# A change to a kernel

A Trainium2 kernel in Tile for eight cores. Each change is traced through the code before it is run; then its result is given, and at the end why.

## The inputs

From the reference program:

~~~python
kernel_name = 'mk_conv_attn_hybrid_d2_conv_nchw512_r2_f0da52'
~~~

The reference program's inputs, by name, type and shape, before any split over the cores:

~~~text
x: bfloat16 [16, 256, 32, 32]
L0_conv_norm_w: bfloat16 [256]
L0_conv_norm_b: bfloat16 [256]
L0_conv_qkv_w: bfloat16 [768, 256]
L0_conv_qkv_b: bfloat16 [768]
L0_conv_proj_w: bfloat16 [256, 256]
L0_conv_proj_b: bfloat16 [256]
L1_ffn_weight: bfloat16 [256, 256]
L1_ffn_bias: bfloat16 [256]
~~~

## The kernel

This version passes the check below.

~~~python
import concourse.bass as bass
import concourse.tile as tile
from concourse import mybir
from concourse.libnrt import PhysicalAddress, get_dma_mask_from_physical, logical_to_physical_core_id
from concourse.masks import make_identity
F32 = mybir.dt.float32
BF16 = mybir.dt.bfloat16
AF = mybir.ActivationFunctionType
OP = mybir.AluOpType
AX = mybir.AxisListType
ET = mybir.EngineType
N_IMG = 2
T = 1024
NT = 8
CHUNKS = [[(6, 2), (4, 2), (2, 2), (0, 2)], [(6, 2), (4, 2), (2, 2), (0, 2)]]
CHUNK_OF = [{i: c for c, (i0, n) in enumerate(ch) for i in range(i0, i0 + n)} for ch in CHUNKS]
LAST = (1, 3)
PARTS = [[[((0, 1), c)] for c in range(4)], [[((0, 1), 4)], [((0, 1), 5)], [((0, 1), 6)], [((0,), 7), ((1,), 8)]]]
VW = 260
HB = 2
REC_MIN, REC_MAX = 1e-15, 1e10
def input_shard_spec():
    return {"x": (("core_a", "core_b", "hbm"), None, None, None)}
def kernel(tc, ins, outs):
    nc = tc.nc
    x = ins["x"]
    out = outs[0].rearrange("(r b) (h p) y z -> b h p r (y z)", p=128, b=N_IMG)
    groups = [list(range(8))]
    with (
        tc.sbuf_pool(name="const", bufs=1) as cp,
        tc.sbuf_pool(name="img", bufs=2) as ip,
        tc.sbuf_pool(name="work", bufs=2) as wp,
        tc.sbuf_pool(name="small", bufs=6) as sp,
        tc.psum_pool(name="ps_s", bufs=2) as ps_s,
        tc.psum_pool(name="ps_a", bufs=2) as ps_a,
        tc.psum_pool(name="ps_m", bufs=2) as ps_m,
    ):
        nc.scalar.preload_act_table_set("natural_log_exp_and_others")
        X = [ip.tile([128, 2, T], BF16, name="X") for _ in range(N_IMG)]
        def load_x(b, h, eng):
            eng.dma_start(out=X[b][:, h, :], in_=x[b].rearrange("(h p) y z -> h p (y z)", p=128)[h])
        load_x(0, 0, nc.sync)
        load_x(0, 1, nc.scalar)
        wqkv = cp.tile([128, 6, 256], BF16, name="wqkv")
        nc.sync.dma_start(out=wqkv[:], in_=ins["L0_conv_qkv_w"].rearrange("(k p) c -> p k c", p=128))
        vrow = cp.tile([12, 128], BF16, name="vrow")
        nc.sync.dma_start(out=vrow[0:2, :], in_=ins["L0_conv_norm_w"].rearrange("(k p) -> k p", p=128))
        nc.sync.dma_start(out=vrow[2:4, :], in_=ins["L0_conv_norm_b"].rearrange("(k p) -> k p", p=128))
        nc.sync.dma_start(out=vrow[4:10, :], in_=ins["L0_conv_qkv_b"].rearrange("(k p) -> k p", p=128))
        nc.sync.dma_start(out=vrow[10:12, :], in_=ins["L1_ffn_bias"].rearrange("(k p) -> k p", p=128))
        wproj = cp.tile([128, 2, 256], BF16, name="wproj")
        nc.sync.dma_start(out=wproj[:], in_=ins["L0_conv_proj_w"].rearrange("(k p) c -> p k c", p=128))
        bp_row = cp.tile([1, 256], BF16, name="bp_row")
        nc.sync.dma_start(out=bp_row[:], in_=ins["L0_conv_proj_b"].rearrange("(o c) -> o c", o=1))
        load_x(1, 0, nc.sync)
        load_x(1, 1, nc.sync)
        wffn = cp.tile([128, 2, 256], BF16, name="wffn")
        nc.sync.dma_start(out=wffn[:], in_=ins["L1_ffn_weight"].rearrange("(k p) c -> p k c", p=128))
        wt = wp.tile([128, T], BF16, name="sq")
        nc.vector.memset(wt[:, 0:512], 0.0)
        ident = cp.tile([128, 128], BF16, name="ident")
        make_identity(nc, ident[:])
        gmat, gmat2 = [cp.tile([128, 128], F32, name=f"gmat{h}") for h in range(2)]
        for t, v in ((gmat, 1.0 / 32), (gmat2, 1.0 / 64)):
            nc.gpsimd.memset(t[:], 0.0)
            for g in range(4):
                nc.gpsimd.memset(t[32 * g:32 * g + 32, 32 * g:32 * g + 32], v)
        onesm = cp.tile([128, 128], F32, name="onesm")
        nc.gpsimd.memset(onesm[:], 1.0 / 65536)
        ones_bf = cp.tile([128, 128], BF16, name="ones_bf")
        nc.gpsimd.memset(ones_bf[:], 1.0)
        ones_f = cp.tile([128, 1], F32, name="ones_f")
        nc.gpsimd.memset(ones_f[:], 1.0)
        eps5 = cp.tile([128, 1], F32, name="eps5")
        nc.gpsimd.memset(eps5[:], 1e-5)
        tiny = cp.tile([128, 1], F32, name="tiny")
        nc.gpsimd.memset(tiny[:], 1e-30)
        neg1 = cp.tile([128, 1], F32, name="neg1")
        nc.gpsimd.memset(neg1[:], -1.0)
        V, TN = [], []
        for b in range(N_IMG):
            V.append([cp.tile([128, VW], BF16, name=f"V{b}{j}") for j in range(NT)])
            TN.append([cp.tile([128, VW], BF16, name=f"TN{b}{j}") for j in range(NT)])
            for j in range(NT):
                nc.gpsimd.memset(V[b][j][:, 256:257], 1.0)
                nc.gpsimd.memset(TN[b][j][:, 256:257], 1.0)
        OB = [[cp.tile([128, 2, n * 128], BF16, name=f"ob{b}{c}") for c, (_, n) in enumerate(CHUNKS[b])]
              for b in range(N_IMG)]
        flags = cp.tile([1, 2], mybir.dt.int32, name="flags")
        stage = [[cp.tile([128, 7, 2 * n * 128], BF16, name=f"stage{b}{c}") for c, (_, n) in enumerate(CHUNKS[b])]
                 for b in range(N_IMG)]
        stages = [t[:] for row in stage for t in row]
        def load_vecs():
            pv = ps_s.tile([128, 12], BF16, name="s")
            nc.tensor.transpose(pv[:], vrow[:], ident[0:12, 0:12])
            vf = cp.tile([128, 12], F32, name="vf")
            nc.vector.tensor_copy(out=vf[:], in_=pv[:])
            vecs = cp.tile([128, 12], BF16, name="vecs")
            nc.vector.tensor_copy(out=vecs[:], in_=pv[:])
            return vf, vecs
        A = cp.tile([128, 2, 256], BF16, name="A")
        wpT = cp.tile([128, 2, 256], BF16, name="wpT")
        wvp = cp.tile([128, 2, 256], BF16, name="wvp")
        bvb = cp.tile([128, 2, 128], BF16, name="bvb")
        def weights_qk():
            pm = ps_m.tile([128, 2, 256], F32, name="m")
            for hc in range(2):
                for k in range(2):
                    nc.tensor.matmul(pm[:, hc, :], lhsT=wqkv[:, k, hc * 128:hc * 128 + 128],
                                     rhs=wqkv[:, 2 + k, :], start=k == 0, stop=k == 1)
            return pm
        def weights_pt():
            pt = ps_s.tile([128, 2, 256], BF16, name="s")
            for a in range(2):
                for k in range(2):
                    nc.tensor.transpose(pt[:, k, a * 128:a * 128 + 128],
                                        wproj[:, a, k * 128:k * 128 + 128], ident[:])
            nc.vector.tensor_copy(out=wpT[:], in_=pt[:])
        def weights_vp():
            pm = ps_m.tile([128, 2, 256], F32, name="m")
            for hc in range(2):
                for k in range(2):
                    nc.tensor.matmul(pm[:, hc, :], lhsT=wqkv[:, 4 + k, hc * 128:hc * 128 + 128],
                                     rhs=wpT[:, k, :], start=k == 0, stop=k == 1)
            return pm
        def weights_bv():
            for k in range(2):
                nc.vector.tensor_scalar(bvb[:, k, :], ones_bf[:], vf[:, 8 + k:9 + k], None, OP.mult)
        pw = ps_s.tile([128, T], F32, name="s")
        def warm(n):
            for _ in range(n):
                nc.tensor.matmul(pw[:, 0:512], lhsT=wt[:, 0:128], rhs=wt[:, 0:512], start=True, stop=True)
        tot = cp.tile([128, 2], F32, name="tot")
        def weights_ffn_sums():
            junk = wp.tile([128, T], BF16, name="sq")
            w = wffn[:].rearrange("p k c -> p (k c)")
            nc.scalar.activation(junk[:, 0:512], w, AF.Copy, accum_out=tot[:, 0:1])
            nc.scalar.activation(junk[:, 0:512], w, AF.Abs, accum_out=tot[:, 1:2])
        def weights_ffn():
            pm = ps_m.tile([128, 2], F32, name="m")
            nc.tensor.matmul(pm[:], lhsT=onesm[:], rhs=tot[:], start=True, stop=True)
            mg = cp.tile([128, 2], F32, name="mg")
            nc.vector.tensor_copy(out=mg[:], in_=pm[:])
            gt = wp.tile([128, 2, 256], BF16, name="z")
            lt = wp.tile([128, 2, 256], BF16, name="z")
            sg = cp.tile([128, 2, 256], BF16, name="sg")
            nc.gpsimd.tensor_scalar(gt[:], wffn[:], mg[:, 0:1], 0.0, OP.subtract, OP.is_gt)
            nc.gpsimd.tensor_scalar(lt[:], wffn[:], mg[:, 0:1], 0.0, OP.subtract, OP.is_lt)
            nc.gpsimd.tensor_tensor(sg[:], gt[:], lt[:], OP.subtract)
            g7 = cp.tile([128, 1], F32, name="g7")
            nc.vector.tensor_scalar(g7[:], mg[:, 1:2], 7.0, None, OP.mult)
            qb = cp.tile([128, 2], F32, name="qb")
            nc.vector.tensor_scalar(qb[:], vf[:, 10:12], 7.0, 192.0, OP.mult, OP.add)
            return sg, g7, qb
        def gn_stats(b, parts, mv):
            st = {}
            for h, w in parts:
                st[h] = sp.tile([128, w // 512, 6], F32, name="gst")
                for i in range(w // 512):
                    nc.vector.bn_stats(out=st[h][:, i, :], in_=X[b][:, h, i * 512:i * 512 + 512])
            for h, _ in parts:
                nc.vector.bn_aggr(out=mv[:, h, :], in_=st[h][:])
            for h, _ in parts:
                nc.vector.scalar_tensor_tensor(mv[:, h, 1:2], mv[:, h, 0:1], mv[:, h, 0:1], mv[:, h, 1:2],
                                               OP.mult, OP.add)
        def gn_rest(b):
            acc = sp.tile([128, 2], F32, name="gacc")
            junk = wp.tile([128, T], BF16, name="sq")
            xr = X[b][:, 1, 512:T]
            nc.scalar.activation(junk[:, 0:512], xr, AF.Copy, scale=1.0 / 512, accum_out=acc[:, 0:1])
            nc.scalar.activation(junk[:, 0:512], xr, AF.Square, scale=512.0 ** -0.5, accum_out=acc[:, 1:2])
            return acc
        def gn_var(im, mv, pg=None):
            nw, nb = vf[:, 0:2], vf[:, 2:4]
            if pg is None:
                pg = ps_m.tile([128, 4], F32, name="m")
                nc.tensor.matmul(pg[:], lhsT=gmat[:], rhs=mv[:].rearrange("p h a -> p (h a)"), start=True, stop=True)
            else:
                nc.tensor.matmul(pg[:, 2:4], lhsT=gmat2[:], rhs=mv[:, 1, :], start=False, stop=True)
                nc.tensor.matmul(pg[:, 0:2], lhsT=gmat[:], rhs=mv[:, 0, :], start=True, stop=True)
            pv = pg[:].rearrange("p (h a) -> p a h", h=2)
            msq = sp.tile([128, 2], F32, name="gmsq")
            nc.scalar.activation(msq[:], pv[:, 0, :], AF.Square)
            im.va = sp.tile([128, 2], F32, name="gva")
            nc.vector.scalar_tensor_tensor(im.va[:], msq[:], -1.0, pv[:, 1, :], OP.mult, OP.add)
            nc.vector.tensor_scalar(im.va[:], im.va[:], 0.0, 1e-5, OP.max, OP.add)
            im.nmw = sp.tile([128, 2], F32, name="gnmw")
            nc.vector.scalar_tensor_tensor(im.nmw[:], pv[:, 0, :], -1.0, nw, OP.mult, OP.mult)
        def gn_coef(im):
            nw, nb = vf[:, 0:2], vf[:, 2:4]
            rs = sp.tile([128, 2], F32, name="grs")
            nc.scalar.activation(rs[:], im.va[:], AF.Ln)
            nc.scalar.activation(rs[:], rs[:], AF.Exp, scale=-0.5)
            im.As = ip.tile([128, 2, 256], BF16, name="As")
            im.t = ip.tile([128, 2], F32, name="gt_")
            im.tb = ip.tile([128, 2], BF16, name="gtb")
            im.s = ip.tile([128, 2], F32, name="gs")
            for h in range(2):
                nc.vector.tensor_scalar(im.As[:, h, :], A[:, h, :], rs[:, h:h + 1], nw[:, h:h + 1], OP.mult, OP.mult)
                if h == 0:
                    for k in range(2):
                        nc.vector.scalar_tensor_tensor(im.tb[:, k:k + 1], im.nmw[:, k:k + 1], rs[:, k:k + 1],
                                                       nb[:, k:k + 1], OP.mult, OP.add)
            nc.vector.tensor_tensor(im.s[:], rs[:], nw, OP.mult)
            for k in range(2):
                nc.vector.scalar_tensor_tensor(im.t[:, k:k + 1], im.nmw[:, k:k + 1], rs[:, k:k + 1],
                                               nb[:, k:k + 1], OP.mult, OP.add)
        def transpose_x(im, j):
            pt = ps_a.tile([128, 2, 256], BF16, name="a")
            for q in range(2):
                for h in range(2):
                    nc.tensor.transpose(pt[:, q, h * 128:h * 128 + 128],
                                        X[im.b][:, h, (j + q) * 128:(j + q) * 128 + 128], ident[:])
            nc.scalar.activation(im.t1[:, j:j + 2, :], pt[:], AF.Copy)
        class Image:
            pass
        def attn1_init(im):
            im.Wv = ip.tile([128, 2, 256], BF16, name="Wv")
            im.gb = ip.tile([128, 2], F32, name="gb")
            im.Gs = [ip.tile([128, T], BF16, name=f"Gs{k}") for k in range(2)]
            im.rec = ip.tile([128, NT], F32, name="rec1")
            im.t1 = ip.tile([128, NT, 256], F32, name="t1")
            im.mv = ip.tile([128, NT, 2], F32, name="mv1")
            im.uT = ip.tile([128, 2, T], BF16, name="uT")
            im.E1, im.E2, im.lt, im.dg = [], {}, {}, {}
        def attn1_g(im):
            for n in range(2):
                pg0 = ps_s.tile([128, 512], F32, name="s")
                pg1 = ps_a.tile([128, 512], F32, name="a")
                for k in range(2):
                    for hc in range(2):
                        nc.tensor.matmul((pg1 if hc else pg0)[:], lhsT=im.As[:, k, hc * 128:hc * 128 + 128],
                                         rhs=X[im.b][:, k, n * 512:n * 512 + 512], start=k == 0, stop=k == 1)
                    if n == 0 and k == 0:
                        pk = ps_m.tile([128, 2], F32, name="m")
                        for hc in range(2):
                            o = pk[:, hc:hc + 1]
                            for j in range(2):
                                nc.tensor.matmul(o, lhsT=wqkv[:, 2 + j, hc * 128:hc * 128 + 128],
                                                 rhs=vecs[:, 4 + j:5 + j], start=j == 0, stop=False)
                            for j in range(2):
                                nc.tensor.matmul(o, lhsT=A[:, j, hc * 128:hc * 128 + 128],
                                                 rhs=im.tb[:, j:j + 1], start=False, stop=j == 1)
                        nc.vector.tensor_tensor(im.gb[:], pk[:], im.s[:], OP.mult)
                cs = slice(n * 512, n * 512 + 512)
                nc.scalar.activation(im.Gs[0][:, cs], pg0[:], AF.Identity, bias=im.gb[:, 0:1], scale=im.s[:, 0:1])
                nc.vector.tensor_scalar(im.Gs[1][:, cs], pg1[:], im.s[:, 1:2], im.gb[:, 1:2], OP.mult, OP.add)
        def attn1_const(im):
            t = im.t
            for h in range(2):
                nc.vector.tensor_scalar(im.Wv[:, h, :], wvp[:, h, :], im.s[:, h:h + 1], None, OP.mult)
            tbb = ip.tile([128, 2, 128], BF16, name="tbb")
            for k in range(2):
                nc.vector.tensor_scalar(tbb[:, k, :], ones_bf[:], t[:, k:k + 1], None, OP.mult)
            pc = ps_m.tile([128, 256], F32, name="m")
            for k in range(2):
                nc.tensor.matmul(pc[:], lhsT=tbb[:, k, :], rhs=wvp[:, k, :], start=k == 0, stop=False)
            for k in range(2):
                nc.tensor.matmul(pc[:], lhsT=bvb[:, k, :], rhs=wpT[:, k, :], start=False, stop=False)
            nc.tensor.matmul(pc[:], lhsT=ones_bf[0:1, :], rhs=bp_row[:], start=False, stop=True)
            im.crow = ip.tile([128, 256], F32, name="crow")
            nc.vector.tensor_copy(out=im.crow[:], in_=pc[:])
        def attn1_s(im, j):
            b = im.b
            ps = ps_s.tile([128, T], F32, name="s")
            order = [(k, n) for n in range(2) for k in range(2)] if j == 0 else [(k, n) for k in range(2) for n in range(2)]
            for k, n in order:
                nc.tensor.matmul(ps[:, n * 512:n * 512 + 512], lhsT=X[b][:, k, j * 128:j * 128 + 128],
                                 rhs=im.Gs[k][:, n * 512:n * 512 + 512], start=k == 0, stop=k == 1)
            e = ip.tile([128, T], BF16, name=f"E{j}")
            nc.scalar.activation(e[:], ps[:], AF.Exp, scale=1.0 / 16)
            im.E1.append(e)
        def attn1_v(im, j):
            b = im.b
            pv = ps_a.tile([128, 512], F32, name="a")
            for k in range(2):
                nc.tensor.matmul(pv[:, 0:256], lhsT=X[b][:, k, j * 128:j * 128 + 128], rhs=im.Wv[:, k, :],
                                 start=k == 0, stop=k == 1)
            nc.vector.tensor_tensor(V[b][j][:, 0:256], pv[:, 0:256], im.crow[:], OP.add)
        def attn1_av(im, i, lhs=None):
            b = im.b
            pa = ps_a.tile([128, 512], F32, name="a")
            for j in range(NT):
                l = im.E1[j][:, i * 128:i * 128 + 128] if lhs is None else lhs[:, j * 128:j * 128 + 128]
                nc.tensor.matmul(pa[:, 0:257], lhsT=l, rhs=V[b][j][:, 0:257], start=j == 0, stop=j == NT - 1)
            nc.vector.reciprocal(im.rec[:, i:i + 1], pa[:, 256:257])
            nc.vector.scalar_tensor_tensor(im.t1[:, i, :], pa[:, 0:256], im.rec[:, i:i + 1], im.t1[:, i, :],
                                           OP.mult, OP.add)
            bs = sp.tile([128, 6], F32, name="bs")
            nc.vector.bn_stats(out=bs[:], in_=im.t1[:, i, :])
            nc.vector.bn_aggr(out=im.mv[:, i, :], in_=bs[:])
            if i % HB == HB - 1:
                ln1_vec(im, i - HB + 1)
        def attn1_check(im):
            lo = sp.tile([128, NT], F32, name="lo")
            okm = sp.tile([128, 1], F32, name="okm")
            nc.vector.tensor_scalar(lo[:], im.rec[:], REC_MIN, None, OP.is_ge)
            nc.vector.scalar_tensor_tensor(lo[:], im.rec[:], REC_MAX, lo[:], OP.is_le, OP.mult)
            nc.vector.tensor_reduce(out=okm[:], in_=lo[:], axis=AX.X, op=OP.min)
            pf = ps_m.tile([1, 1], F32, name="m")
            nc.tensor.matmul(pf[:], lhsT=okm[:], rhs=ones_f[:], start=True, stop=True)
            nc.vector.tensor_copy(out=flags[:, im.b:im.b + 1], in_=pf[:])
        def attn1_exact(im):
            b = im.b
            for j in range(0, NT, 2):
                transpose_x(im, j)
            for i in range(NT):
                ps = ps_s.tile([128, T], F32, name="s")
                for k in range(2):
                    for n in range(2):
                        nc.tensor.matmul(ps[:, n * 512:n * 512 + 512], lhsT=im.Gs[k][:, i * 128:i * 128 + 128],
                                         rhs=X[b][:, k, n * 512:n * 512 + 512], start=k == 0, stop=k == 1)
                mx = sp.tile([128, 1], F32, name="mx")
                nc.vector.tensor_reduce(out=mx[:], in_=ps[:], axis=AX.X, op=OP.max)
                nc.vector.tensor_scalar(mx[:], mx[:], -1.0 / 16, None, OP.mult)
                e = wp.tile([128, T], BF16, name="sq")
                nc.scalar.activation(e[:], ps[:], AF.Exp, bias=mx[:], scale=1.0 / 16)
                pt = ps_m.tile([128, T], BF16, name="m")
                for j in range(NT):
                    nc.tensor.transpose(pt[:, j * 128:j * 128 + 128], e[:, j * 128:j * 128 + 128], ident[:])
                et = wp.tile([128, T], BF16, name="sq")
                nc.vector.tensor_copy(out=et[:], in_=pt[:])
                attn1_av(im, i, et)
                if i % HB == HB - 1:
                    ln1_u(im, i - HB + 1)
                    attn2_s(im, i - 1)
                    attn2_s(im, i)
        def ln1_vec(im, i0):
            b, mv = im.b, im.mv
            va = mv[:, i0:i0 + HB, 1]
            ro = sp.tile([128, 2 * HB], F32, name="ro")
            nc.scalar.activation(ro[:, 0:HB], va, AF.Ln, bias=eps5[:])
            nc.scalar.activation(ro[:, HB:], va, AF.Ln, bias=tiny[:], scale=256.0)
            nc.scalar.activation(ro[:, 0:HB], ro[:, 0:HB], AF.Exp, scale=-0.5)
            nc.scalar.activation(ro[:, HB:], ro[:, HB:], AF.Exp, scale=-0.5)
            den = sp.tile([128, HB], F32, name="den")
            nc.vector.scalar_tensor_tensor(den[:], ro[:, HB:], 1e-12, ro[:, 0:HB], OP.mult, OP.add)
            nc.vector.reciprocal(den[:], den[:])
            im.dg[i0] = []
            for q in range(HB):
                i = i0 + q
                nc.vector.tensor_scalar(TN[b][i][:, 0:256], im.t1[:, i, :], mv[:, i, 0:1], ro[:, q:q + 1],
                                        OP.subtract, OP.mult)
                d = wp.tile([128, 128], BF16, name="dg", bufs=4)
                nc.vector.tensor_scalar(d[:], ident[:], ro[:, HB + q:HB + q + 1], den[:, q:q + 1], OP.mult, OP.mult)
                im.dg[i0].append(d)
        def ln1_u(im, i0):
            pu = ps_m.tile([128, 2, HB * 128], F32, name="m")
            for q in range(HB):
                for hc in range(2):
                    nc.tensor.matmul(pu[:, hc, q * 128:q * 128 + 128], lhsT=TN[im.b][i0 + q][:, hc * 128:hc * 128 + 128],
                                     rhs=im.dg[i0][q][:], start=True, stop=True)
            nc.scalar.activation(im.uT[:, :, i0 * 128:i0 * 128 + HB * 128], pu[:], AF.Copy)
        def attn2_s(im, i):
            uT = im.uT
            w = i * 128 + 128
            ps = ps_s.tile([128, T], F32, name="s")
            for k in range(2):
                for lo in range(0, w, 512):
                    hi = min(lo + 512, w)
                    nc.tensor.matmul(ps[:, lo:hi], lhsT=uT[:, k, i * 128:w], rhs=uT[:, k, lo:hi],
                                     start=k == 0, stop=k == 1)
            sq = wp.tile([128, T], BF16, name="sq")
            nc.scalar.activation(sq[:, 0:w], ps[:, 0:w], AF.Square)
            if im.b == 0:
                im.E2[i] = ip.tile([128, w], BF16, name=f"F{i}", bufs=1)
            else:
                im.E2[i] = ip.tile([128, T], BF16, name=f"E{i}")
            nc.scalar.activation(im.E2[i][:, 0:w], sq[:, 0:w], AF.Exp, bias=neg1[:])
        def attn2_t(im, i):
            if i <= 0:
                return
            w = i * 128
            pt = (ps_s.tile([128, T], BF16, name="s") if im.b else ps_m.tile([128, T], BF16, name="m"))
            for j in range(i):
                nc.tensor.transpose(pt[:, j * 128:j * 128 + 128], im.E2[i][:, j * 128:j * 128 + 128], ident[:])
            im.lt[i] = wp.tile([128, (NT - 1) * 128], BF16, name="LT")
            if im.b == 0:
                nc.vector.tensor_copy(out=im.lt[i][:, 0:w], in_=pt[:, 0:w])
            else:
                nc.scalar.activation(im.lt[i][:, 0:w], pt[:, 0:w], AF.Copy)
        def attn2_av(im, i):
            b, c0 = im.b, i * 128
            pa = ps_a.tile([128, 512], F32, name="a")
            for n, j in enumerate([*range(i, NT), *range(i)]):
                lhs = im.E2[j][:, c0:c0 + 128] if j >= i else im.lt[i][:, j * 128:j * 128 + 128]
                nc.tensor.matmul(pa[:, 0:257], lhsT=lhs, rhs=TN[b][j][:, 0:257], start=n == 0, stop=n == NT - 1)
            c = CHUNK_OF[b][i]
            i0, n = CHUNKS[b][c]
            q = i - i0
            if c not in im.t3:
                im.t3[c] = wp.tile([128, 2, 256], BF16, name="t3")
                im.mv2[c] = sp.tile([128, n, 2], F32, name="mv2")
            t3, mv = im.t3[c], im.mv2[c]
            rec = sp.tile([128, 1], F32, name="rec2")
            nc.vector.reciprocal(rec[:], pa[:, 256:257])
            nc.vector.scalar_tensor_tensor(t3[:, q, :], pa[:, 0:256], rec[:], im.t1[:, i, :], OP.mult, OP.add)
            bs = sp.tile([128, 6], F32, name="bs")
            nc.vector.bn_stats(out=bs[:], in_=t3[:, q, :])
            nc.vector.bn_aggr(out=mv[:, q, :], in_=bs[:])
            last = (b, c) == LAST
            if last or q == 0:
                qs = range(q, q + 1) if last else range(n)
                r2 = sp.tile([128, 2], F32, name="r2")
                nc.scalar.activation(r2[:, 0:len(qs)], mv[:, qs[0]:qs[-1] + 1, 1], AF.Ln, bias=eps5[:])
                nc.scalar.activation(r2[:, 0:len(qs)], r2[:, 0:len(qs)], AF.Exp, scale=-0.5)
                if c not in im.z:
                    im.z[c] = wp.tile([128, 2, 256], BF16, name="z")
                for q in qs:
                    nc.vector.tensor_scalar(im.z[c][:, q, :], t3[:, q, :], mv[:, q, 0:1], r2[:, q - qs[0]:q - qs[0] + 1],
                                            OP.subtract, OP.mult)
        def ffn_t(im, c):
            n = CHUNKS[im.b][c][1]
            pz = ps_m.tile([128, 2, 2, n * 128], BF16, name="m")
            zT = wp.tile([128, 2, 256], BF16, name="zT")
            tT = wp.tile([128, 2, 256], F32, name="tT")
            im.zT[c], im.tT[c] = zT, tT
            def transposes(src, w, q):
                for h in range(2):
                    nc.tensor.transpose(pz[:, w, h, q * 128:q * 128 + 128], src[:, q, h * 128:h * 128 + 128], ident[:])
            def copies(lo, hi):
                nc.scalar.activation(zT[:, :, lo:hi], pz[:, 0, :, lo:hi], AF.Copy)
                nc.scalar.activation(tT[:, :, lo:hi], pz[:, 1, :, lo:hi], AF.Copy, bias=-192.0 / 7)
            if (im.b, c) == LAST:
                for q in reversed(range(n)):
                    transposes(im.t3[c], 1, q)
                    transposes(im.z[c], 0, q)
                    copies(q * 128, q * 128 + 128)
            else:
                for q in range(n):
                    transposes(im.t3[c], 1, q)
                for q in range(n):
                    transposes(im.z[c], 0, q)
                copies(0, n * 128)
        def ffn_mm(im, c):
            if (im.b, c) == LAST:
                ffn_cols(im, c, 128, 256)
                ffn_cols(im, c, 0, 128)
            else:
                ffn_cols(im, c, 0, 256)
        def ffn_cols(im, c, lo, hi):
            sg, g7, qb = W2
            py = ps_a.tile([128, 2, hi - lo], F32, name="a")
            qt = wp.tile([128, 2, 256], BF16, name="qt")
            for o in range(2):
                for k in range(2):
                    nc.tensor.matmul(py[:, o, :], lhsT=sg[:, k, o * 128:o * 128 + 128], rhs=im.zT[c][:, k, lo:hi],
                                     start=k == 0, stop=k == 1)
            for o in ((1, 0) if (im.b, c, lo) == (*LAST, 0) and hi == 128 else (0, 1)):
                qo = qt[:, o, lo:hi]
                if o == 1 and (im.b, c, lo) == (*LAST, 0) and hi == 128:
                    nc.vector.tensor_scalar(qo, py[:, o, :], g7[:], qb[:, o:o + 1], OP.mult, OP.add)
                else:
                    nc.scalar.activation(qo, py[:, o, :], AF.Identity, bias=qb[:, o:o + 1], scale=g7[:])
                nc.vector.tensor_scalar(qo, qo, 185.0, 199.0, OP.max, OP.min)
                nc.vector.scalar_tensor_tensor(OB[im.b][c][:, o, lo:hi], qo, 1.0 / 7, im.tT[c][:, o, lo:hi],
                                               OP.mult, OP.add)
        def load_ok(b, engines):
            return nc.values_load(flags[0:1, b:b + 1], engines=engines, min_val=0, max_val=128)
        def place(arm):
            me = arm.logical % 8
            base = arm.logical - me
            return me, base, PhysicalAddress.from_phys(logical_to_physical_core_id(base, arm.node_id_4), node_id=arm.node_id_4)
        def send(cc, arm, b):
            me, base, dst = place(arm)
            for c in range(len(CHUNKS[b])):
                w = CHUNKS[b][c][1] * 128
                for hs, sem in PARTS[b][c]:
                    lo, hi = hs[0] * w, (hs[-1] + 1) * w
                    cc.remote_dma(stage[b][c][:, me - 1, lo:hi], OB[b][c][:].rearrange("p h t -> p (h t)")[:, lo:hi],
                                  remote_sem=cc.sems[sem], pid=dst.pnc, routing_id=dst.rid,
                                  dma_engine_mask=get_dma_mask_from_physical(arm.pa.phys, dst.phys))
        def tokens(b, c):
            i0, n = CHUNKS[b][c]
            return slice(i0 * 128, (i0 + n) * 128)
        def store_own(eng, b, c):
            for hs, _ in PARTS[b][c]:
                h = slice(hs[0], hs[-1] + 1)
                eng.dma_start(out=out[b, h, :, 0, tokens(b, c)].rearrange("h p t -> p h t"), in_=OB[b][c][:, h, :])
        def gather(cc):
            for arm in tc.SwitchCoreId([ET.Pool, ET.SP], n=128):
                me, base, dst = place(arm)
                if me:
                    with tc.If(load_ok(0, [ET.Pool]) + load_ok(1, [ET.Pool]) >= 256):
                        for b in range(N_IMG):
                            send(cc, arm, b)
                    continue
                cc.wait_entry_barrier(synchronizes=stages)
                inc = 0
                for r in range(1, 8):
                    m = get_dma_mask_from_physical(logical_to_physical_core_id(base + r, arm.node_id_4), dst.phys)
                    inc += bin(m).count("1")
                for b in range(N_IMG):
                    for c in range(len(CHUNKS[b])):
                        if (b, c) != LAST:
                            store_own(nc.sync, b, c)
                        if (b, c + 1) == LAST:
                            store_own(nc.sync, b, c + 1)
                        w = CHUNKS[b][c][1] * 128
                        st = stage[b][c][:].rearrange("p r (h t) -> h p r t", h=2)
                        for hs, sem in PARTS[b][c]:
                            lo, hi = hs[0] * w, (hs[-1] + 1) * w
                            cc.wait_inc(cc.sems[sem], inc, acquire=[stage[b][c][:, :, lo:hi]])
                            for h in hs:
                                nc.sync.dma_start(out=out[b, h, :, 1:8, tokens(b, c)], in_=st[h])
        def fallback(cc, ims):
            engines = [ET.PE, ET.Activation, ET.DVE, ET.Pool]
            ok = load_ok(0, engines) + load_ok(1, engines)
            with tc.If(ok < 256):
                for im in ims:
                    im.E2, im.lt, im.dg, im.t3, im.mv2, im.z, im.zT, im.tT = {}, {}, {}, {}, {}, {}, {}, {}
                    attn1_exact(im)
                    for p in range(-1, NT + 3):
                        step2(im, p)
                    for c in range(len(CHUNKS[im.b])):
                        store_own(nc.gpsimd, im.b, c)
                for arm in tc.SwitchCoreId([ET.Pool], n=128):
                    for b in range(N_IMG):
                        if arm.logical % 8:
                            send(cc, arm, b)
        with tc.collective(replica_groups=groups, shared_outs=stages, sems=9) as cc:
            ia, ib = Image(), Image()
            for b, im in enumerate((ia, ib)):
                im.b = b
                im.t3, im.mv2, im.z, im.zT, im.tT = {}, {}, {}, {}, {}
            def step2(im, p):
                if 0 <= p + 1 < NT:
                    attn2_t(im, NT - 2 - p)
                if 0 <= p < NT:
                    attn2_av(im, NT - 1 - p)
                if p >= 3 and p % 2 == 1:
                    ffn_t(im, (p - 3) // 2)
                if p >= 4 and p % 2 == 0:
                    ffn_mm(im, (p - 4) // 2)
            with tc.manual_schedule(engines={ET.PE, ET.DVE, ET.Activation}):
                warm(5)
                acc0 = gn_rest(0)
                mv0 = sp.tile([128, 2, 2], F32, name="gmv")
                gn_stats(0, ((0, T), (1, 512)), mv0)
                attn1_init(ia)
                px = [ps_a.tile([128, 4, 256], BF16, name="a") for _ in range(2)]
                for h in range(2):
                    for j in range(NT):
                        nc.tensor.transpose(px[j // 4][:, j % 4, h * 128:h * 128 + 128],
                                            X[0][:, h, j * 128:j * 128 + 128], ident[:])
                nc.scalar.activation(ia.t1[:, 0:2, :], px[0][:, 0:2, :], AF.Copy)
                pg = ps_m.tile([128, 4], F32, name="m")
                vf, vecs = load_vecs()
                pq = weights_qk()
                nc.tensor.matmul(pg[:, 2:4], lhsT=gmat2[:], rhs=acc0[:], start=True, stop=False)
                nc.scalar.activation(A[:], pq[:], AF.Copy)
                gn_var(ia, mv0, pg)
                weights_pt()
                pvp = weights_vp()
                gn_coef(ia)
                nc.scalar.activation(ia.t1[:, 2:4, :], px[0][:, 2:4, :], AF.Copy)
                nc.scalar.activation(ia.t1[:, 4:8, :], px[1][:], AF.Copy)
                attn1_g(ia)
                nc.scalar.activation(wvp[:], pvp[:], AF.Copy)
                attn1_s(ia, 0)
                weights_bv()
                mv1 = sp.tile([128, 2, 2], F32, name="gmv")
                for j in range(1, NT):
                    attn1_s(ia, j)
                    if j == 1:
                        attn1_const(ia)
                    if j == 5:
                        gn_var(ib, mv1)
                    attn1_v(ia, j - 1)
                    if j in (1, 2):
                        gn_stats(1, ((j - 1, T),), mv1)
                    if j == 5:
                        gn_coef(ib)
                        attn1_init(ib)
                attn1_v(ia, 7)
                attn1_g(ib)
                weights_ffn_sums()
            def scores_b(j):
                attn1_s(ib, j)
                attn1_v(ib, j)
            def run(im, ops):
                for op in ops.split():
                    n = int(op[1:])
                    if op[0] == "s":
                        attn1_s(im, n)
                        attn1_v(im, n)
                    else:
                        {"v": attn1_av, "u": ln1_u, "r": attn2_s, "p": step2, "x": transpose_x,
                         "T": attn2_t, "A": attn2_av, "F": ffn_t, "M": ffn_mm}[op[0]](im, n)
            attn1_const(ib)
            run(ia, "v0")
            run(ib, "s0")
            run(ia, "v1")
            run(ib, "s1 x0")
            run(ia, "v2")
            run(ib, "s2 x2")
            W2 = weights_ffn()
            run(ia, "v3 u0")
            run(ib, "s3 x4")
            run(ia, "r0 r1 v4")
            run(ib, "s4 x6")
            run(ia, "v5 u2")
            run(ib, "s5")
            run(ia, "r2 r3 v6")
            run(ib, "s6")
            run(ia, "v7 u4")
            run(ib, "s7")
            run(ia, "r4 r5")
            run(ib, "v0 v1 v2")
            run(ia, "u6")
            attn1_check(ia)
            run(ib, "v3")
            run(ia, "r6 r7")
            run(ib, "v4 u0 v5 r0 r1")
            run(ib, "v6 u2")
            run(ia, "p-1 p0")
            run(ib, "v7 r2 r3")
            run(ia, "p1")
            run(ib, "u4")
            run(ia, "p2")
            run(ib, "r4 r5 u6")
            attn1_check(ib)
            run(ia, "p3")
            run(ib, "r6 r7")
            run(ia, "p4 p5 p6")
            run(ib, "p-1")
            run(ia, "p7")
            run(ib, "p0")
            run(ia, "p8")
            run(ib, "p1")
            run(ia, "p9")
            run(ib, "p2")
            run(ia, "p10")
            run(ib, "p3 p4 T1 F1 A2 A1 M1 F2 A0 M2 F3 M3")
            gather(cc)
            fallback(cc, [ia, ib])
~~~

## The check

Each version is built for the chip and then run in the instruction-level simulator with its race detector on. The run must end, and the outputs must be finite and agree with the reference within bounds. A version can fail by a data race, a semaphore race, a deadlock, NaN or inf, wrong values, a read of memory that it has not written, or a refusal by the build. The simulator fills memory that was never written with NaN and refuses most reads of bytes that still belong to an earlier tile. Tile gives a tile its slot at its first write; tiles of one tag take their slots in the order in which the code first writes them, while other ready work may be reordered; a deadlock over slots is found when the kernel is built.

## Change 1, to the kernel above

~~~diff
--- before.py
+++ after.py
@@ -361,7 +361,10 @@
                     nc.tensor.matmul(ps[:, lo:hi], lhsT=uT[:, k, i * 128:w], rhs=uT[:, k, lo:hi],
                                      start=k == 0, stop=k == 1)
             sq = wp.tile([128, T], BF16, name="sq")
-            nc.scalar.activation(sq[:, 0:w], ps[:, 0:w], AF.Square)
+            if im.b == 1 and i == 6:
+                nc.vector.tensor_tensor(sq[:, 0:w], ps[:, 0:w], ps[:, 0:w], OP.mult)
+            else:
+                nc.scalar.activation(sq[:, 0:w], ps[:, 0:w], AF.Square)
             if im.b == 0:
                 im.E2[i] = ip.tile([128, w], BF16, name=f"F{i}", bufs=1)
             else:
~~~

### Trace

1. The diff has one hunk, in `attn2_s`. For `im.b == 1 and i == 6` the Square on ScalarE becomes `nc.vector.tensor_tensor(sq[:, 0:w], ps[:, 0:w], ps[:, 0:w], OP.mult)`. It touches `ps` (pool `ps_s`, tag "s", F32 [128, 1024], two 2 KiB banks) and `sq` (pool `wp`, tag "sq", BF16 [128, 1024], two slots). No tile, tag, shape or index is added.

2. How often does the branch run? `run(ib, "r6 r7")` calls `attn2_s(ib, 6)` once on the main path, with w = 6*128+128 = 896. `r0` to `r5` and `r7` of image 1, and all of image 0, take the `else` line. `attn1_exact` calls `attn2_s` with i = 6 inside `fallback`, so for `ib` the same instruction is emitted there too. It is built in either case, even if the runtime `If` is not taken.

3. Are the bytes read written first? For i = 6 the loop `for lo in range(0, w, 512)` gives [0, 512) and [512, 896). Each k writes both ranges: k = 0 with `start=True`, k = 1 with `stop=True`. So `ps[:, 0:896]` is complete, and the read ends exactly at 896. The two ranges lie in separate banks, 2048 bytes and 1536 bytes. Nothing unwritten is read.

4. Is the read ordered behind the matmuls? `ps` is a pool tile and Tile tracks the access by whichever engine makes it. The reader moves from ScalarE to VectorE, and the wait on TensorE moves with it. The later Exp on ScalarE, `nc.scalar.activation(im.E2[i][:, 0:w], sq[:, 0:w], AF.Exp, bias=neg1[:])`, now depends on a VectorE write of `sq`, tracked the same way. Bank collisions do not arise: the matmuls have finished, and no other engine touches these two banks until the tile's release.

5. Can slots deadlock? `sq` is still first written after `ps` and read by the following Exp. The order of first writes on tags "s" and "sq" is unchanged: one `ps`, then one `sq` per call. VectorE work ahead of it, such as `attn2_av(ia, 3)` from `p3` or the check of `ib`, does not need this `sq` or this `ps`. This call is outside `tc.manual_schedule`, whose block ended with `weights_ffn_sums()`, so no fixed engine order is violated. No cycle forms.

6. Is the output legal? `sq` is BF16 in SBUF, so the PSUM rule on 4-byte writes does not apply. Shapes of all three operands are [128, 896]. All start at partition 0, and the quadrant rule on two SBUF inputs does not concern two PSUM inputs.

7. Are the inputs legal? Both in0 and in1 are `ps[:, 0:w]`, and both are tensor streams from PSUM. The Trainium skill's page "PSUM — Partial Sum Buffer" states that a VectorE instruction may take at most one tensor input from PSUM, and that a second one is read as zeros with no error from the chip. The exceptions are pointer scalars and the match-value pairs; a full-width `tensor_tensor` is neither. That both names are the same tile gives no exemption, because each operand is streamed separately.

8. Does the rest of the kernel contain such a form? In `gn_var`, the mean square goes through `nc.scalar.activation(msq[:], pv[:, 0, :], AF.Square)` into SBUF, and the following `scalar_tensor_tensor` takes `msq` from SBUF and only `pv[:, 1, :]` from PSUM. `attn1_av` and `attn2_av` take `pa` as one tensor, with `rec` in SBUF and `t1` in SBUF. `attn1_g` pairs `pk` with `im.s` in SBUF. So the added line is the only VectorE instruction with two PSUM tensor inputs.

9. What would follow if it were built and ran by the chip's rule? `sq` would be 0 over 896 columns, and `E2[6]` would be exp(-1) throughout instead of exp(score² - 1). The result stays finite, with altered attention weights in token block 6 and in its mirrored uses through `attn2_t`. Whether that exceeds the bounds cannot be read off the printed lines, nor whether the simulator models the zeros.

10. Weighing: ordering, slots and written bytes all close. The operand rule in step 7 is broken on every schedule, and it is met at build time if operands are checked there. The printed lines do not show the builder's check, so a run with correct or slightly wrong numbers remains possible. The forecast is a refusal by the build over the two PSUM inputs.

Verdict before the run: the build refuses it (chance of passing: 27 in 100).

### Result

The version was refused by the build.

~~~text
AssertionError: tensor_tensor: in0 and in1 cannot both be in PSUM; an instruction reads at most one non-scalar input from PSUM (copy one to SBUF first)
~~~

## Trying a fix

Step 7 already found this fault: the message's in0 and in1 are the two `ps[:, 0:w]` operands of the added `nc.vector.tensor_tensor`. A repair can supply one factor from SBUF; `sq`, allocated already, can hold that copy before it receives the square.

~~~diff
--- before.py
+++ after.py
@@ -363,5 +363,6 @@
             sq = wp.tile([128, T], BF16, name="sq")
             if im.b == 1 and i == 6:
-                nc.vector.tensor_tensor(sq[:, 0:w], ps[:, 0:w], ps[:, 0:w], OP.mult)
+                nc.vector.tensor_copy(out=sq[:, 0:w], in_=ps[:, 0:w])
+                nc.vector.tensor_tensor(sq[:, 0:w], ps[:, 0:w], sq[:, 0:w], OP.mult)
             else:
                 nc.scalar.activation(sq[:, 0:w], ps[:, 0:w], AF.Square)
~~~

The multiply now reads only `ps` from PSUM, and the square stays on VectorE. The copy fills all 896 columns first, in the same `sq` slot, so no space or slot is added. New risks are the mixed F32 and BF16 inputs, the in-place output, and one extra BF16 rounding of a factor. The output matches `sq` in dtype and addresses, and the rounding is small beside the BF16 storage already used. A pass is expected. Chance of passing: 93 in 100.

The patched version passed the check.

The run confirms that the build accepts the patched multiply and that the outputs stay within the bounds; the patched version was not run on a chip. The patch cures the fault: the square stays on VectorE, with `ps` as the one PSUM input. It gives up the F32 value of one factor, now rounded to BF16, and adds a second VectorE instruction. That rounding is not small beside the BF16 storage of the square, as the try says: its relative bound is the same. The check's result does not show how far the values moved.

## Why change 1 failed

The rule that decides the case is the limit of one PSUM tensor input per VectorE instruction, which the Trainium skill's PSUM page states and the builder enforces. Before the change, `nc.scalar.activation(sq[:, 0:w], ps[:, 0:w], AF.Square)` met no such limit, since a square by activation reads its tensor once. The refusal comes while the instruction is being built, so order and slots play no part.

The trace in hindsight. Steps 7 and 8 hold: the first decides the case, and the second is borne out by the printed code, where the other VectorE operations on two tensors take at most one from PSUM.

Step 5 is false in one detail: `p3` runs `attn2_av(im, NT - 1 - p)` with p = 3, which is `attn2_av(ia, 4)`, not `attn2_av(ia, 3)`. Its conclusion about slots does not rest on that index.

Step 10 left open whether the builder checks operands; the message settles that it does. Step 9's question of the bounds is moot for the version with change 1, because that version was never built. The run of the patched version says nothing on it, since no second PSUM input is left there. No second fault showed.

To carry over. When an elementwise operation moves from ScalarE to VectorE and a one-input square becomes a product of a tile with itself, check where both inputs live: VectorE takes at most one PSUM tensor input, even if both are the same view.
